# First full kernel: fused layer norm, decayed-memory attention in 32-step tiles and quantised FFN, hand-synchronised over five engines

A Trainium2 kernel in raw Bass, reviewed for correctness before it was run.

## The reference

~~~python
import numpy as np
import jax
import jax.numpy as jnp
def _softmax(x, axis=-1):
    return jax.nn.softmax(x, axis=axis)
def _gelu(x):
    return jax.nn.gelu(x, approximate=True)
def _silu(x):
    return jax.nn.silu(x)
def _sigmoid(x):
    return jax.nn.sigmoid(x)
def _layernorm(x, axis=-1, eps=1e-05):
    m = jnp.mean(x, axis=axis, keepdims=True)
    v = jnp.var(x, axis=axis, keepdims=True)
    return (x - m) / jnp.sqrt(v + eps)
def _scatter_add(tgt, idx, src, axis=0):
    return tgt.at[idx].add(src)
def _segment_sum(src, seg, n):
    return jax.ops.segment_sum(src, seg, n)
kernel_name = 'mk_recurrent_d1_jaxref_r2_b293b9'
def setup_inputs(seed: int=0):
    np.random.seed(seed)
    _w = jnp.asarray
    def _L0_attn_setup():
        import jax, jax.numpy as jnp
        import numpy as np
        HIDDEN = 512
        MEM = 128
        DECAY = 0.99
        def _reference_tuple_inner(x, Wq, Wk, Wv, Wo, gate, M0):
            b = x.shape[0]
            q = jnp.einsum('bsh,mh->bsm', x, Wq)
            k = jnp.einsum('bsh,mh->bsm', x, Wk)
            v = jnp.einsum('bsh,mh->bsm', x, Wv)
            qT = jnp.swapaxes(q, 0, 1)
            kT = jnp.swapaxes(k, 0, 1)
            vT = jnp.swapaxes(v, 0, 1)
            def step(M, qkv):
                q_t, k_t, v_t = qkv
                r_t = q_t @ M.T
                outer = v_t.T @ k_t / b
                M_new = DECAY * M + outer
                return (M_new, r_t)
            _, rT = jax.lax.scan(step, M0, (qT, kT, vT))
            retrieved = jnp.swapaxes(rT, 0, 1)
            output = jnp.einsum('bsm,hm->bsh', retrieved, Wo)
            gate_value = jax.nn.sigmoid(gate)
            return (output * gate_value, gate_value)
        key = jax.random.key(seed)
        ks = jax.random.split(key, 6)
        x = jax.random.normal(ks[0], (4, 2048, HIDDEN), dtype=jnp.float32)
        scale = 0.02
        Wq = jax.random.normal(ks[1], (MEM, HIDDEN), dtype=jnp.float32) * scale
        Wk = jax.random.normal(ks[2], (MEM, HIDDEN), dtype=jnp.float32) * scale
        Wv = jax.random.normal(ks[3], (MEM, HIDDEN), dtype=jnp.float32) * scale
        Wo = jax.random.normal(ks[4], (HIDDEN, MEM), dtype=jnp.float32) * scale
        gate = jnp.zeros((1,), dtype=jnp.float32)
        M0 = jnp.zeros((MEM, MEM), dtype=jnp.float32)
        return {'x': x, 'Wq': Wq, 'Wk': Wk, 'Wv': Wv, 'Wo': Wo, 'gate': gate, 'M0': M0}
    _L0_attn_in = _L0_attn_setup()
    def _L0_ffn_setup():
        import jax, jax.numpy as jnp
        import numpy as np
        B, S, H, F, G = (8, 1024, 512, 2048, 128)
        EPS = 1e-05
        def _dequant(q, scales, g):
            K, N = q.shape
            w = (q.astype(jnp.float32) - 128.0).reshape(K // g, g, N) * scales[:, None, :]
            return w.reshape(K, N)
        key = jax.random.key(seed)
        ks = jax.random.split(key, 8)
        x = jax.random.normal(ks[0], (B, S, H), dtype=jnp.float32)
        ln_gamma = jnp.ones((H,), jnp.float32)
        ln_beta = jnp.zeros((H,), jnp.float32)
        fc1_q = jax.random.randint(ks[1], (H, F), 0, 128, dtype=jnp.int32)
        fc2_q = jax.random.randint(ks[2], (F, H), 0, 128, dtype=jnp.int32)
        fc1_scales = jax.random.uniform(ks[3], (H // G, F), jnp.float32) * 0.02 + 0.001
        fc2_scales = jax.random.uniform(ks[4], (F // G, H), jnp.float32) * 0.02 + 0.001
        fc1_bias = jax.random.normal(ks[5], (F,), jnp.float32) * 0.02
        fc2_bias = jax.random.normal(ks[6], (H,), jnp.float32) * 0.02
        return {'x': x, 'ln_gamma': ln_gamma, 'ln_beta': ln_beta, 'fc1_q': fc1_q, 'fc1_scales': fc1_scales, 'fc1_bias': fc1_bias, 'fc2_q': fc2_q, 'fc2_scales': fc2_scales, 'fc2_bias': fc2_bias}
    _L0_ffn_in = _L0_ffn_setup()
    _d = {'L0_attn_x': _L0_attn_in['x'], 'L0_attn_Wq': _L0_attn_in['Wq'], 'L0_attn_Wk': _L0_attn_in['Wk'], 'L0_attn_Wv': _L0_attn_in['Wv'], 'L0_attn_Wo': _L0_attn_in['Wo'], 'L0_attn_gate': _L0_attn_in['gate'], 'L0_attn_M0': _L0_attn_in['M0'], 'L0_ffn_ln_gamma': _L0_ffn_in['ln_gamma'], 'L0_ffn_ln_beta': _L0_ffn_in['ln_beta'], 'L0_ffn_fc1_q': _L0_ffn_in['fc1_q'], 'L0_ffn_fc1_scales': _L0_ffn_in['fc1_scales'], 'L0_ffn_fc1_bias': _L0_ffn_in['fc1_bias'], 'L0_ffn_fc2_q': _L0_ffn_in['fc2_q'], 'L0_ffn_fc2_scales': _L0_ffn_in['fc2_scales'], 'L0_ffn_fc2_bias': _L0_ffn_in['fc2_bias']}
    _x0 = _d['L0_attn_x']
    _d['L0_attn_x'] = jax.random.normal(jax.random.fold_in(jax.random.key(seed), 1), (4, 2048, 512), dtype=_x0.dtype)
    del _x0
    return _d
def reference(L0_attn_x, L0_attn_Wq, L0_attn_Wk, L0_attn_Wv, L0_attn_Wo, L0_attn_gate, L0_attn_M0, L0_ffn_ln_gamma, L0_ffn_ln_beta, L0_ffn_fc1_q, L0_ffn_fc1_scales, L0_ffn_fc1_bias, L0_ffn_fc2_q, L0_ffn_fc2_scales, L0_ffn_fc2_bias):
    def _L0_attn_ref(x, Wq, Wk, Wv, Wo, gate, M0):
        import jax, jax.numpy as jnp
        import numpy as np
        HIDDEN = 512
        MEM = 128
        DECAY = 0.99
        def _reference_tuple_inner(x, Wq, Wk, Wv, Wo, gate, M0):
            b = x.shape[0]
            q = jnp.einsum('bsh,mh->bsm', x, Wq)
            k = jnp.einsum('bsh,mh->bsm', x, Wk)
            v = jnp.einsum('bsh,mh->bsm', x, Wv)
            qT = jnp.swapaxes(q, 0, 1)
            kT = jnp.swapaxes(k, 0, 1)
            vT = jnp.swapaxes(v, 0, 1)
            def step(M, qkv):
                q_t, k_t, v_t = qkv
                r_t = q_t @ M.T
                outer = v_t.T @ k_t / b
                M_new = DECAY * M + outer
                return (M_new, r_t)
            _, rT = jax.lax.scan(step, M0, (qT, kT, vT))
            retrieved = jnp.swapaxes(rT, 0, 1)
            output = jnp.einsum('bsm,hm->bsh', retrieved, Wo)
            gate_value = jax.nn.sigmoid(gate)
            return (output * gate_value, gate_value)
        return _reference_tuple_inner(x, Wq, Wk, Wv, Wo, gate, M0)[0]
    def _L0_ffn_ref(x, ln_gamma, ln_beta, fc1_q, fc1_scales, fc1_bias, fc2_q, fc2_scales, fc2_bias):
        import jax, jax.numpy as jnp
        import numpy as np
        B, S, H, F, G = (8, 1024, 512, 2048, 128)
        EPS = 1e-05
        def _dequant(q, scales, g):
            K, N = q.shape
            w = (q.astype(jnp.float32) - 128.0).reshape(K // g, g, N) * scales[:, None, :]
            return w.reshape(K, N)
        residual = x
        mu = jnp.mean(x, axis=-1, keepdims=True)
        var = jnp.mean(jnp.square(x - mu), axis=-1, keepdims=True)
        h = (x - mu) * jax.lax.rsqrt(var + EPS) * ln_gamma + ln_beta
        hf = h.reshape(-1, H)
        w1 = _dequant(fc1_q, fc1_scales, G)
        y = hf @ w1 + fc1_bias
        y = jax.nn.silu(y)
        w2 = _dequant(fc2_q, fc2_scales, G)
        z = y @ w2 + fc2_bias
        return residual + 0.5 * z.reshape(residual.shape)
    x = L0_attn_x
    xn = _layernorm(x, axis=-1)
    s = _L0_attn_ref(xn, L0_attn_Wq, L0_attn_Wk, L0_attn_Wv, L0_attn_Wo, L0_attn_gate, L0_attn_M0)
    g = _silu(_L0_ffn_ref(xn, L0_ffn_ln_gamma, L0_ffn_ln_beta, L0_ffn_fc1_q, L0_ffn_fc1_scales, L0_ffn_fc1_bias, L0_ffn_fc2_q, L0_ffn_fc2_scales, L0_ffn_fc2_bias))
    x = x + s * g
    return x
_drawn_inputs = setup_inputs
def setup_inputs(seed=0):
    import zlib
    import numpy as np
    out = dict(_drawn_inputs(seed))
    spreads = {'L0_attn_M0': (0.0, 0.1), 'L0_ffn_ln_gamma': (1.0, 0.2), 'L0_ffn_ln_beta': (0.0, 0.1)}
    factors = {}
    for name, (base, spread) in spreads.items():
        noise = np.random.default_rng([zlib.crc32(name.encode()), seed]).standard_normal(out[name].shape)
        drawn = base * np.exp(spread * noise) if base else spread * noise
        out[name] = jnp.asarray(drawn.astype(out[name].dtype))
    for name, factor in factors.items():
        out[name] = (out[name] * factor).astype(out[name].dtype)
    return out
~~~

## The kernel

A first version; none has passed the check yet.

The kernel computes both layer norms, the recurrent memory read, the dequantised two-layer FFN, the SiLU gate and the residual in one pass over 16 chunks of 128 time steps. The recurrence is turned into masked matmuls over tiles of 32 steps by 4 batch rows, with the decay folded into q, k and the mask. FFN and q/k/v projection products run as fp16 high and low parts with power-of-two scales, derived from the data except for `G_SCALE`. A fixed schedule of 64 slots per chunk interleaves FFN matmuls with attention side jobs, and every hand-over is a counted semaphore.

~~~python
from contextlib import ExitStack
import numpy as np
import concourse.bass as bass
from concourse import mybir
F32 = mybir.dt.float32
F16 = mybir.dt.float16
I32 = mybir.dt.int32
ALU = mybir.AluOpType
ACT = mybir.ActivationFunctionType
AX = mybir.AxisListType
P = 128
EPS = 1e-5
DECAY = float(np.float32(0.99))
ZERO_POINT = 128.0
G_SCALE = 1024.0
TOP = 2.0 ** 14
ROW_STEPS = 10
TINY = 1e-30
EXACT_Q = 1920.0
SIDE = {}
for _i in range(4):
    for _n, _job in enumerate(("qkv", "qkt", "scores", "read", "wo")):
        SIDE[12 * _i + 2 * _n] = (_job, _i)
for _k in range(4):
    SIDE[48 + 4 * _k] = ("turn", _k)
SIDE_BANK = {e: n % 2 for n, e in enumerate(sorted(SIDE))}
BEFORE_IN_BANK = {e: sorted(SIDE)[n - 2] for n, e in enumerate(sorted(SIDE))}
def build(nc, x, wqkv, wo, gate, m0, gamma, beta, q1, s1, b1, q2, s2, s2_flat, b2, out):
    B, S, H = x.shape
    M = m0.shape[0]
    F = q1.shape[1]
    KC = H // P
    FB = F // P
    TAU = P // B
    NT = 4
    T = NT * P
    STEPS_T = NT * TAU
    NCH = S // STEPS_T
    QKV = 3 * M
    DECAY_TILE = DECAY ** TAU
    assert KC == NT == 4 and FB == 16 and NCH % 2 == 0 and M == P
    ctx = ExitStack()
    with ctx:
        def sb(name, shape, dt):
            return ctx.enter_context(nc.sbuf_tensor(name, shape, dt))
        def sem(name):
            return ctx.enter_context(nc.semaphore(name))
        q1_sb = sb("q1_sb", [P, KC, 4, 2, T], F16)
        w2_sb = sb("w2_sb", [P, FB, 2, H], F16)
        q1_in_sb = q1_sb[:].rearrange("p g n t c -> p g n (t c)").bitcast(I32)
        q2_in_sb = w2_sb[:].rearrange("p j t h -> p j (t h)").bitcast(I32)
        wqkv_hi = sb("wqkv_hi", [P, KC, QKV], F16)
        wqkv_lo = sb("wqkv_lo", [P, KC, QKV], F16)
        wo_sb = sb("wo_sb", [P, H], F32)
        par = sb("par", [P, 2 * KC + FB + 2 * FB * KC], F32)
        gamma_c = par[:, 0:KC]
        beta_c = par[:, KC:2 * KC]
        b1_c = par[:, 2 * KC:2 * KC + FB]
        s1_c = par[:, 2 * KC + FB:2 * KC + FB + FB * KC]
        s2_c = par[:, 2 * KC + FB + FB * KC:]
        gate_c = sb("gate_c", [P, 2], F32)
        b2_half = sb("b2_half", [P, H], F32)
        quarter_tops = sb("quarter_tops", [P, 4], F32)
        tops = sb("tops", [P, 6], F32)
        all_tops = sb("all_tops", [P, 6], F32)
        w2_tops = sb("w2_tops", [P, 2], F32)
        all_w2_tops = sb("all_w2_tops", [P, 2], F32)
        bound = sb("bound", [P, 5], F32)
        pow2 = sb("pow2", [P, 5], F32)
        up = sb("up", [P, 5], F32)
        up_h, up_wqkv, up_q1, up_y, up_w2 = (up[:, n:n + 1] for n in range(5))
        mix = sb("mix", [P, 4], F32)
        gamma_s = sb("gamma_s", [P, KC], F32)
        beta_s = sb("beta_s", [P, KC], F32)
        s1_s = sb("s1_s", [P, KC * FB], F32)
        q1_shift = sb("q1_shift", [P, 1], F32)
        w2_up = sb("w2_up", [P, 1], F32)
        z_down = sb("z_down", [P, 1], F32)
        slow_q1 = sb("slow_q1", [P, 1], I32)
        tau_i = sb("tau_i", [P, 2], I32)
        tau_c = sb("tau_c", [P, 2], F32)
        tau_row = sb("tau_row", [P, P], I32)
        decay_c = sb("decay_c", [P, 2], F32)
        powers = sb("powers", [P, 3], F32)
        in_c = sb("in_c", [P, 3], F32)
        ident = sb("ident", [P, P], F32)
        mask = sb("mask", [P, P], F32)
        half_neg = sb("half_neg", [P, 2, NT], F32)
        xt = sb("xt", [P, 2, NT, H], F32)
        g_rows = sb("g_rows", [P, NT, H], F32)
        pre = sb("pre", [P, NT, H], F32)
        s_rows = sb("s_rows", [P, NT, H], F32)
        g_hi = sb("g_hi", [P, KC, T], F16)
        g_lo = sb("g_lo", [P, KC, T], F16)
        h_full = sb("h_full", [P, 2, T], F32)
        h_hi = sb("h_hi", [P, 2, KC, T], F16)
        h_lo = sb("h_lo", [P, 2, KC, T], F16)
        acc = sb("acc", [P, 2, T], F32)
        y_full = sb("y_full", [P, 2, T], F32)
        y_hi = sb("y_hi", [P, 4, T], F16)
        y_lo = sb("y_lo", [P, 4, T], F16)
        qkv = sb("qkv", [P, 2, QKV], F32)
        qk_t = sb("qk_t", [P, 2 * P], F32)
        s_mask = sb("s_mask", [P, P], F32)
        r_t = sb("r_t", [P, P], F32)
        mem_t = sb("mem_t", [P, M], F32)
        fin = sb("fin", [P, 2, H], F32)
        out_sb = sb("out_sb", [P, 2, H], F32)
        wide = sb("wide", [P, 2, T], F32)
        wqkv_in = pre[:].rearrange("p i h -> p (i h)")[:, 0:KC * QKV].rearrange("p (k n) -> p k n", k=KC)
        s2_row = out_sb
        stat6 = sb("stat6", [P, NT, 6], F32)
        mv = sb("mv", [P, 2, NT, 2], F32)
        rs = sb("rs", [P, 2, NT], F32)
        nmr = sb("nmr", [P, 2, NT], F32)
        gs = sb("gs", [P, 2, NT], F32)
        v2 = sb("v2", [P, 4, NT], F32)
        row_c = sb("row_c", [P, 2, 3, NT], F32)
        blk = [ctx.enter_context(nc.psum_tensor(f"blk{n}", [P, T], F32)) for n in range(2)]
        side = [ctx.enter_context(nc.psum_tensor(f"side{n}", [P, T], F32)) for n in range(2)]
        z = [ctx.enter_context(nc.psum_tensor(f"z{n}", [P, H], F32)) for n in range(NT)]
        par_in, wq_in, wo_in, m_in, gate_in, b2_in = (
            sem(n) for n in ("par_in", "wq_in", "wo_in", "m_in", "gate_in", "b2_in"))
        q1_in = [sem(f"q1_in{n}") for n in range(4)]
        q2_in = [sem(f"q2_in{n}") for n in range(4)]
        s2_in = [sem(f"s2_in{n}") for n in range(2)]
        x_in = [sem(f"x_in{n}") for n in range(2)]
        dve_link, pool_link = sem("dve_link"), sem("pool_link")
        gate_done, wo_gated = sem("gate_done"), sem("wo_gated")
        tops_done, all_tops_done = sem("tops_done"), sem("all_tops_done")
        w2_tops_done, all_w2_tops_done = sem("w2_tops_done"), sem("all_w2_tops_done")
        h_scales, s1_scaled, q1_scale, wqkv_split = (
            sem(n) for n in ("h_scales", "s1_scaled", "q1_scale", "wqkv_split"))
        ident_done, tau_made, tau_done, decay_done, in_c_done = (
            sem(n) for n in ("ident_done", "tau_made", "tau_done", "decay_done", "in_c_done"))
        b2_halved = sem("b2_halved")
        slow_known = sem("slow_known")
        q1_wide, q1_hi_done, q1_done = sem("q1_wide"), sem("q1_hi_done"), sem("q1_done")
        w2_quarter, row_c_done = sem("w2_quarter"), sem("row_c_done")
        w2_wide, w2_hi_done, w2_done = sem("w2_wide"), sem("w2_hi_done"), sem("w2_done")
        blk_done = sem("blk_done")
        acc_first = sem("acc_first")
        acc_done = sem("acc_done")
        silu_done = sem("silu_done")
        y_hi_done = sem("y_hi_done")
        y_lo_done = sem("y_lo_done")
        ffn2_done = sem("ffn2_done")
        z_done = sem("z_done")
        fin_done = sem("fin_done")
        fin_silu = sem("fin_silu")
        fin_mul = sem("fin_mul")
        out_done = sem("out_done")
        stored = [sem(f"stored{n}") for n in range(2)]
        bn_done = sem("bn_done")
        mv_done = sem("mv_done")
        rows_step = sem("rows_step")
        rows_done = sem("rows_done")
        g_done = sem("g_done")
        turn_done = sem("turn_done")
        turn_act = sem("turn_act")
        g_lo_done = sem("g_lo_done")
        h_hi_done = sem("h_hi_done")
        h_done = sem("h_done")
        qkv_done = sem("qkv_done")
        qkv_out = sem("qkv_out")
        qkt_done = sem("qkt_done")
        qkt_out = sem("qkt_out")
        scores_done = sem("scores_done")
        masked = sem("masked")
        read_done = sem("read_done")
        r_out = sem("r_out")
        mem_done = sem("mem_done")
        wo_done = sem("wo_done")
        s_out = sem("s_out")
        pre_act = sem("pre_act")
        pre_done = sem("pre_done")
        block = ctx.enter_context(nc.Block())
        def wait(eng, s, count):
            if not (isinstance(count, int) and count <= 0):
                eng.wait_ge(s, count)
        def each_chunk(eng, body):
            body(0, 0, 1, True, False)
            with eng.Fori(0, NCH // 2 - 1) as it:
                body(it * 2 + 1, 1, it + 2, False, False)
                body(it * 2 + 2, 0, it + 2, False, False)
            body(NCH - 1, 1, 0, False, True)
        @block.sync
        def _(sp):
            def load_x(c, parity):
                for b in range(B):
                    sp.dma_start(xt[b * TAU:(b + 1) * TAU, parity, :, :],
                                 x[b, bass.ds(c * STEPS_T, STEPS_T), :].rearrange("(i t) h -> t i h", t=TAU)
                                 ).then_inc(x_in[parity], 16)
            def store(c, i):
                sp.wait_ge(out_done, 4 * c + i + 1)
                for b in range(B):
                    sp.dma_start(out[b, bass.ds(c * STEPS_T + i * TAU, TAU), :],
                                 out_sb[b * TAU:(b + 1) * TAU, i % 2, :]).then_inc(stored[i % 2], 16)
            load_x(0, 0)
            sp.dma_start(wqkv_in, wqkv).then_inc(wq_in, 16)
            for n in range(4):
                sp.dma_start(q1_in_sb[:, :, n, :], q1.rearrange("(g p) (n c) -> n p g c", p=P, n=4)[n]
                             ).then_inc(q1_in[n], 16)
            sp.dma_start(wo_sb[:], wo).then_inc(wo_in, 16)
            sp.dma_start(mem_t[:], m0).then_inc(m_in, 16)
            for n in range(4):
                sp.dma_start(q2_in_sb[:, 4 * n:4 * n + 4, :], q2.rearrange("(n j p) h -> n p j h", n=4, p=P)[n]
                             ).then_inc(q2_in[n], 16)
            load_x(1, 1)
            for j in range(FB):
                if j >= 2:
                    sp.wait_ge(w2_wide, j - 1)
                sp.dma_start(s2_row[:, j % 2, :], s2[j, :].partition_broadcast(P)).then_inc(s2_in[j % 2], 16)
            def body(c, parity, loads, first, last):
                if not first:
                    for i in range(NT):
                        store(c - 1, i)
                    if not last:
                        load_x(c + 1, 1 - parity)
            each_chunk(sp, body)
            for i in range(NT):
                store(NCH - 1, i)
            for n in range(2):
                sp.wait_ge(stored[n], 64 * 2 * NCH)
        @block.tensor
        def _(pe):
            def bank_free(c, e):
                before = BEFORE_IN_BANK[e]
                job, i = SIDE[before]
                c_before = c if before < e else c - 1
                if job == "turn":
                    c_before = c_before + 1
                read, per_job = {"qkv": (qkv_out, 3), "qkt": (qkt_out, 1), "scores": (masked, 1),
                                 "read": (mem_done, 1), "wo": (s_out, 1), "turn": (g_lo_done, 1)}[job]
                pe.wait_ge(read, per_job * (4 * c_before + i + 1))
            def turn(c, k, bank):
                if k == 0:
                    pe.wait_ge(g_done, 4 * c + 4)
                for i in range(NT):
                    mm = pe.transpose(side[bank][:, i * P:(i + 1) * P], g_rows[:, i, k * P:(k + 1) * P], ident[:])
                mm.then_inc(turn_done, 1)
            def run_side(c, e):
                job, i = SIDE[e]
                bank = side[SIDE_BANK[e]]
                bank_free(c, e)
                if job == "turn":
                    turn(c + 1, i, SIDE_BANK[e])
                elif job == "qkv":
                    if i == 0:
                        pe.wait_ge(g_lo_done, 4 * c + 4)
                    rows = slice(i * P, (i + 1) * P)
                    for k in range(KC):
                        for n, (a, w) in enumerate(((g_hi, wqkv_hi), (g_lo, wqkv_hi), (g_hi, wqkv_lo))):
                            mm = pe.matmul(bank[:, 0:QKV], a[:, k, rows], w[:, k, :],
                                           start=(k == 0 and n == 0), stop=(k == KC - 1 and n == 2))
                    mm.then_inc(qkv_done, 1)
                elif job == "qkt":
                    pe.wait_ge(qkv_out, 3 * (4 * c + i + 1))
                    pe.transpose(bank[:, 0:P], qkv[:, i % 2, 0:M], ident[:])
                    pe.transpose(bank[:, P:2 * P], qkv[:, i % 2, M:2 * M], ident[:]).then_inc(qkt_done, 1)
                elif job == "scores":
                    pe.wait_ge(qkt_out, 4 * c + i + 1)
                    pe.matmul(bank[:, 0:P], qk_t[:, P:2 * P], qk_t[:, 0:P], start=True, stop=True
                              ).then_inc(scores_done, 1)
                elif job == "read":
                    pe.wait_ge(masked, 4 * c + i + 1)
                    wait(pe, mem_done, 4 * c + i)
                    pe.matmul(bank[:, 0:P], mem_t[:], qk_t[:, 0:P], start=True, stop=False)
                    pe.matmul(bank[:, 0:P], qkv[:, i % 2, 2 * M:3 * M], s_mask[:], start=False, stop=True)
                    pe.matmul(bank[:, P:2 * P], qkv[:, i % 2, M:2 * M], qkv[:, i % 2, 2 * M:3 * M],
                              start=True, stop=True).then_inc(read_done, 1)
                elif job == "wo":
                    pe.wait_ge(r_out, 4 * c + i + 1)
                    pe.matmul(bank[:], r_t[:], wo_sb[:], start=True, stop=True).then_inc(wo_done, 1)
            def ffn1(c, parity, j, g, slow, first):
                e = 4 * j + g
                if g == 2:
                    pe.wait_ge(acc_first, 16 * c + j + 1)
                elif g == 3:
                    pe.wait_ge(acc_done, 48 * c + 3 * j + 1)
                else:
                    wait(pe, acc_done, 48 * c + 3 * (j - 1) + 2 + g)
                if j == 0:
                    pe.wait_ge(h_done, 4 * c + g + 1)
                if first:
                    pe.wait_ge(q1_done, 4 * (j // 4) + g + 1)
                terms = [(0, h_hi), (0, h_lo)] + ([(1, h_hi)] if slow else [])
                for n, (w, a) in enumerate(terms):
                    mm = pe.matmul(blk[e % 2][:], q1_sb[:, g, j // 4, w, j % 4 * P:(j % 4 + 1) * P], a[:, parity, g, :],
                                   start=(n == 0), stop=(n == len(terms) - 1))
                mm.then_inc(blk_done, 1)
            def ffn2(c, j, i, first):
                if i == 0:
                    pe.wait_ge(y_lo_done, 16 * c + j + 1)
                    if first:
                        pe.wait_ge(w2_done, j + 1)
                if j == 0:
                    wait(pe, fin_done, 4 * (c - 1) + i + 1)
                rows = slice(i * P, (i + 1) * P)
                for n, (a, w) in enumerate(((y_hi, 0), (y_lo, 0), (y_hi, 1))):
                    mm = pe.matmul(z[i][:], a[:, j % 4, rows], w2_sb[:, j, w, :],
                                   start=(j == 0 and n == 0), stop=(j == FB - 1 and n == 2))
                if j == FB - 1:
                    mm.then_inc(z_done, 1)
                elif i == NT - 1:
                    mm.then_inc(ffn2_done, 1)
            def all_chunks(slow):
                def body(c, parity, loads, first, last):
                    for j in range(FB):
                        for g in range(KC):
                            e = 4 * j + g
                            ffn1(c, parity, j, g, slow, first)
                            if j >= 2:
                                ffn2(c, j - 2, g, first)
                            elif not first:
                                ffn2(c - 1, j + FB - 2, g, False)
                            if e in SIDE and not (last and SIDE[e][0] == "turn"):
                                run_side(c, e)
                each_chunk(pe, body)
                for j in (FB - 2, FB - 1):
                    for i in range(NT):
                        ffn2(NCH - 1, j, i, False)
            pe.wait_ge(ident_done, 2)
            for k in range(KC):
                if k >= 2:
                    pe.wait_ge(g_lo_done, k - 1)
                turn(0, k, k % 2)
            pe.wait_ge(wqkv_split, 1)
            pe.wait_ge(wo_gated, 1)
            pe.wait_ge(m_in, 16)
            pe.wait_ge(slow_known, 1)
            slow = pe.value_load(slow_q1[0:1, 0:1], min_val=0, max_val=1)
            with pe.If(slow > 0):
                all_chunks(True)
            with pe.Else():
                all_chunks(False)
        @block.scalar
        def _(act):
            for n, src in enumerate((gamma, beta, b1, s1, s2_flat)):
                act.dma_start((gamma_c, beta_c, b1_c, s1_c, s2_c)[n], src).then_inc(par_in, 16)
            act.dma_start(gate_c[:, 0:1], gate.partition_broadcast(P)).then_inc(gate_in, 16)
            act.dma_start(b2_half[:], b2.partition_broadcast(P)).then_inc(b2_in, 16)
            act.wait_ge(gate_in, 16)
            act.activation(gate_c[:, 1:2], gate_c[:, 0:1], ACT.Sigmoid).then_inc(gate_done, 1)
            def turned(c, k, bank):
                act.wait_ge(turn_done, 4 * c + k + 1)
                wait(act, qkv_done, 4 * c)
                act.activation(g_hi[:, k, :], side[bank][:], ACT.Copy).then_inc(turn_act, 1)
                wait(act, h_done, 4 * c + k - 1)
                act.activation(h_full[:, k % 2, :], side[bank][:], ACT.Identity,
                               bias=beta_s[:, k:k + 1], scale=gamma_s[:, k:k + 1]).then_inc(turn_act, 1)
            def side_out(c, parity, e):
                job, i = SIDE[e]
                bank = side[SIDE_BANK[e]]
                if job == "turn":
                    turned(c + 1, i, SIDE_BANK[e])
                elif job == "qkv":
                    act.wait_ge(qkv_done, 4 * c + i + 1)
                    act.wait_ge(row_c_done, c + 1)
                    wait(act, read_done, 4 * c + i - 1)
                    for n in range(3):
                        act.activation(qkv[:, i % 2, n * M:(n + 1) * M], bank[:, n * M:(n + 1) * M], ACT.Copy,
                                       scale=row_c[:, parity, n, i:i + 1]).then_inc(qkv_out, 1)
                elif job == "qkt":
                    act.wait_ge(qkt_done, 4 * c + i + 1)
                    wait(act, read_done, 4 * c + i)
                    act.activation(qk_t[:], bank[:, 0:2 * P], ACT.Copy).then_inc(qkt_out, 1)
                elif job == "read":
                    act.wait_ge(read_done, 4 * c + i + 1)
                    wait(act, wo_done, 4 * c + i)
                    act.activation(r_t[:], bank[:, 0:P], ACT.Copy).then_inc(r_out, 1)
                elif job == "wo":
                    act.wait_ge(wo_done, 4 * c + i + 1)
                    wait(act, fin_mul, 4 * (c - 1) + i + 1)
                    act.activation(s_rows[:, i, :], bank[:], ACT.Copy).then_inc(s_out, 1)
            def first_block(c, j):
                act.wait_ge(blk_done, 64 * c + 4 * j + 1)
                wait(act, silu_done, 16 * c + j - 1)
                act.activation(acc[:, j % 2, :], blk[0][:], ACT.Identity, bias=b1_c[:, j:j + 1],
                               scale=s1_s[:, j:j + 1]).then_inc(acc_first, 1)
            def silu(c, j):
                act.wait_ge(acc_done, 48 * c + 3 * j + 3)
                wait(act, y_lo_done, 16 * c + j - 1)
                act.activation(y_full[:, j % 2, :], acc[:, j % 2, :], ACT.Silu).then_inc(silu_done, 1)
                act.wait_ge(silu_done, 16 * c + j + 1)
                if j >= 4:
                    act.wait_ge(ffn2_done, 15 * c + j - 3)
                elif j == 3:
                    wait(act, z_done, 4 * c)
                else:
                    wait(act, ffn2_done, 15 * (c - 1) + j + FB - 3)
                act.activation(y_hi[:, j % 4, :], y_full[:, j % 2, :], ACT.Copy, scale=up_y
                               ).then_inc(y_hi_done, 1)
            def gate_silu(c, i):
                act.wait_ge(fin_done, 4 * c + i + 1)
                act.activation(fin[:, i % 2, :], fin[:, i % 2, :], ACT.Silu).then_inc(fin_silu, 1)
            def xn(c, parity, i):
                wait(act, fin_done, 4 * (c - 1) + i + 1)
                act.activation(pre[:, i, :], xt[:, parity, i, :], ACT.Identity, bias=nmr[:, parity, i:i + 1],
                               scale=rs[:, parity, i:i + 1]).then_inc(pre_act, 1)
            def body(c, parity, loads, first, last):
                for j in range(FB):
                    for g in range(KC):
                        e = 4 * j + g
                        if g == 0:
                            first_block(c, j)
                        if e - 1 in SIDE and SIDE[e - 1][0] != "scores" and not (last and SIDE[e - 1][0] == "turn"):
                            side_out(c, parity, e - 1)
                        if g == 2 and j >= 1:
                            silu(c, j - 1)
                        elif g == 2 and not first:
                            silu(c - 1, FB - 1)
                        if not first and 6 <= e < 6 + NT:
                            gate_silu(c - 1, e - 6)
                        if 16 <= e < 16 + 2 * NT and e % 2 == 0:
                            xn(c, parity, (e - 16) // 2)
            act.wait_ge(h_scales, 1)
            for k in range(KC):
                turned(0, k, k % 2)
            act.wait_ge(q1_scale, 1)
            for n in range(FB):
                if n >= 2:
                    act.wait_ge(q1_done, n - 1)
                act.activation(wide[:, n % 2, :], q1_in_sb[:, n % 4, n // 4, :], ACT.Identity,
                               bias=q1_shift[:, 0:1], scale=up_q1).then_inc(q1_wide, 1)
            act.wait_ge(wo_in, 16)
            act.wait_ge(gate_done, 1)
            act.activation(wo_sb[:], wo_sb[:], ACT.Copy, scale=gate_c[:, 1:2]).then_inc(wo_gated, 1)
            act.wait_ge(s1_scaled, 1)
            each_chunk(act, body)
            silu(NCH - 1, FB - 1)
            for i in range(NT):
                gate_silu(NCH - 1, i)
        @block.vector
        def _(dve):
            def stats(c, parity, i, loads):
                if i == 0:
                    dve.wait_ge(x_in[parity], 64 * loads)
                dve.bn_stats(stat6[:, i, :], xt[:, parity, i, :]).then_inc(bn_done, 1)
            def moments(c, parity, i):
                dve.wait_ge(bn_done, 4 * c + i + 1)
                dve.bn_aggr(mv[:, parity, i, :], stat6[:, i, :]).then_inc(mv_done, 1)
            def normalise(c, parity, i):
                if i == 0:
                    dve.wait_ge(rows_done, c + 1)
                    wait(dve, turn_done, 4 * c)
                dve.tensor_scalar(g_rows[:, i, :], xt[:, parity, i, :], mv[:, parity, i, 0:1],
                                  gs[:, parity, i:i + 1], ALU.subtract, ALU.mult).then_inc(g_done, 1)
            def turned_low(c, k, bank):
                dve.wait_ge(turn_act, 2 * (4 * c + k + 1))
                dve.tensor_tensor(g_lo[:, k, :], side[bank][:], g_hi[:, k, :], ALU.subtract
                                  ).then_inc(g_lo_done, 1)
            def side_out(c, e):
                job, i = SIDE[e]
                bank = side[SIDE_BANK[e]]
                if job == "turn":
                    turned_low(c + 1, i, SIDE_BANK[e])
                elif job == "scores":
                    dve.wait_ge(scores_done, 4 * c + i + 1)
                    wait(dve, read_done, 4 * c + i)
                    dve.tensor_tensor(s_mask[:], bank[:, 0:P], mask[:], ALU.mult).then_inc(masked, 1)
                elif job == "read":
                    dve.wait_ge(r_out, 4 * c + i + 1)
                    wait(dve, mem_done, 4 * c + i)
                    dve.scalar_tensor_tensor(mem_t[:], mem_t[:], DECAY_TILE, bank[:, P:2 * P], ALU.mult, ALU.add
                                             ).then_inc(mem_done, 1)
            def add_block(c, j, g):
                dve.wait_ge(blk_done, 64 * c + 4 * j + g + 1)
                if g == 1:
                    dve.wait_ge(acc_first, 16 * c + j + 1)
                else:
                    dve.wait_ge(acc_done, 48 * c + 3 * j + g - 1)
                dve.scalar_tensor_tensor(acc[:, j % 2, :], blk[g % 2][:], s1_s[:, g * FB + j:g * FB + j + 1],
                                         acc[:, j % 2, :], ALU.mult, ALU.add).then_inc(acc_done, 1)
            def y_low(c, j):
                dve.wait_ge(y_hi_done, 16 * c + j + 1)
                dve.scalar_tensor_tensor(y_lo[:, j % 4, :], y_full[:, j % 2, :], up_y, y_hi[:, j % 4, :],
                                         ALU.mult, ALU.subtract).then_inc(y_lo_done, 1)
            def finish(c, i, last=False):
                dve.wait_ge(z_done, 4 * c + i + 1)
                dve.wait_ge(pre_done, 4 * c + i + 1)
                if i >= 2 or last:
                    dve.wait_ge(out_done, 4 * c + i - 1)
                dve.scalar_tensor_tensor(fin[:, i % 2, :], z[i][:], z_down[:, 0:1], pre[:, i, :],
                                         ALU.mult, ALU.add).then_inc(fin_done, 1)
            def w2_top(n):
                dve.wait_ge(q2_in[n], 16)
                dve.tensor_reduce(quarter_tops[:, n:n + 1], q2_in_sb[:, 4 * n:4 * n + 4, :], AX.XY, ALU.max,
                                  apply_absolute_value=True).then_inc(w2_quarter, 1)
            def w2_all_tops():
                dve.wait_ge(w2_quarter, 4)
                dve.tensor_reduce(w2_tops[:, 0:1], quarter_tops[:], AX.X, ALU.max)
                dve.tensor_reduce(w2_tops[:, 1:2], s2_c, AX.X, ALU.max, apply_absolute_value=True
                                  ).then_inc(w2_tops_done, 1)
            def w2_scale():
                dve.wait_ge(all_w2_tops_done, 1)
                link(dve.tensor_scalar(mix[:, 0:1], all_w2_tops[:, 0:1], ZERO_POINT, 0.5, ALU.add, ALU.mult))
                link(dve.tensor_scalar(bound[:, 4:5], mix[:, 0:1], all_w2_tops[:, 1:2], TINY, ALU.mult, ALU.max))
                power_of_two(slice(4, 5))
                link(dve.tensor_scalar(w2_up[:], up_w2, 0.5, None, ALU.mult))
                link(dve.tensor_scalar(z_down[:], pow2[:, 4:5], pow2[:, 3:4], 1.0 / (TOP * TOP), ALU.mult, ALU.mult))
            def w2_parts(j):
                dve.wait_ge(s2_in[j % 2], 16 * (j // 2 + 1))
                dve.scalar_tensor_tensor(wide[:, 0, :], q2_in_sb[:, j, :], -ZERO_POINT, s2_row[:, j % 2, :],
                                         ALU.add, ALU.mult).then_inc(w2_wide, 1)
                dve.wait_ge(w2_wide, j + 1)
                dve.tensor_scalar(w2_sb[:, j, 0, :], wide[:, 0, :], w2_up[:, 0:1], None, ALU.mult
                                  ).then_inc(w2_hi_done, 1)
                dve.wait_ge(w2_hi_done, j + 1)
                dve.scalar_tensor_tensor(w2_sb[:, j, 1, :], wide[:, 0, :], w2_up[:, 0:1], w2_sb[:, j, 0, :],
                                         ALU.mult, ALU.subtract).then_inc(w2_done, 1)
            def body(c, parity, loads, first, last):
                for j in range(FB):
                    for g in range(KC):
                        e = 4 * j + g
                        if g >= 1:
                            add_block(c, j, g)
                        if e - 1 in SIDE and SIDE[e - 1][0] in ("turn", "scores", "read") \
                                and not (last and SIDE[e - 1][0] == "turn"):
                            side_out(c, e - 1)
                        if g == 3 and j >= 1:
                            y_low(c, j - 1)
                        elif g == 3 and not first:
                            y_low(c - 1, FB - 1)
                        if not first and 5 <= e < 5 + NT:
                            finish(c - 1, e - 5)
                        if first and e < 4:
                            w2_top(e)
                        if first and e == 3:
                            w2_all_tops()
                        if first and e == 5:
                            w2_scale()
                        if first and e >= 5 and (e - 5) % 3 == 0 and (e - 5) // 3 < FB:
                            w2_parts((e - 5) // 3)
                        if not last:
                            if e in (24, 26, 28, 30):
                                stats(c + 1, 1 - parity, (e - 24) // 2, loads)
                            if e in (32, 33, 34, 35):
                                moments(c + 1, 1 - parity, e - 32)
                            if e in (42, 43, 44, 45):
                                normalise(c + 1, 1 - parity, e - 42)
            links = [0]
            def link(ins):
                links[0] += 1
                ins.then_inc(dve_link, 1)
                dve.wait_ge(dve_link, links[0])
            def power_of_two(n):
                link(dve.tensor_scalar(pow2[:, n].bitcast(I32), bound[:, n].bitcast(I32), 0x7F800000, None,
                                       ALU.bitwise_and))
                link(dve.reciprocal(up[:, n], pow2[:, n]))
                link(dve.tensor_scalar(up[:, n], up[:, n], TOP, None, ALU.mult))
            def top(n, src, axis=AX.X):
                return dve.tensor_reduce(tops[:, n:n + 1], src, axis, ALU.max, apply_absolute_value=True)
            for i in range(NT):
                stats(0, 0, i, 1)
            for i in range(NT):
                moments(0, 0, i)
            dve.wait_ge(par_in, 16 * 5)
            top(0, gamma_c)
            top(1, beta_c)
            top(2, s1_c)
            top(3, b1_c)
            dve.wait_ge(wq_in, 16)
            top(4, wqkv_in, AX.XY)
            for i in range(NT):
                normalise(0, 0, i)
            for n in range(4):
                dve.wait_ge(q1_in[n], 16)
                last = dve.tensor_reduce(quarter_tops[:, n:n + 1], q1_in_sb[:, :, n, :], AX.XY, ALU.max,
                                         apply_absolute_value=True)
            link(last)
            top(5, quarter_tops[:]).then_inc(tops_done, 1)
            dve.wait_ge(all_tops_done, 1)
            top_gamma, top_beta, top_s1, top_b1, top_wqkv, top_q1 = (all_tops[:, n:n + 1] for n in range(6))
            link(dve.scalar_tensor_tensor(bound[:, 0:1], top_gamma, float(H) ** 0.5, top_beta, ALU.mult, ALU.add))
            link(dve.tensor_copy(bound[:, 1:2], top_wqkv))
            link(dve.tensor_scalar(bound[:, 2:3], top_q1, ZERO_POINT, None, ALU.add))
            link(dve.tensor_scalar(mix[:, 0:1], top_gamma, top_beta, float(H), ALU.add, ALU.mult))
            link(dve.tensor_tensor(mix[:, 1:2], mix[:, 0:1], bound[:, 2:3], ALU.mult))
            link(dve.tensor_scalar(bound[:, 3:4], mix[:, 1:2], top_s1, top_b1, ALU.mult, ALU.add))
            link(dve.tensor_scalar(bound[:, 0:4], bound[:, 0:4], TINY, None, ALU.max))
            power_of_two(slice(0, 4))
            dve.tensor_scalar(gamma_s[:], gamma_c, up_h, 1.0 / G_SCALE, ALU.mult, ALU.mult)
            dve.tensor_scalar(beta_s[:], beta_c, up_h, None, ALU.mult).then_inc(h_scales, 1)
            dve.tensor_scalar(q1_shift[:], up_q1, -ZERO_POINT, None, ALU.mult).then_inc(q1_scale, 1)
            link(dve.tensor_scalar(slow_q1[:], top_q1, EXACT_Q, None, ALU.is_gt))
            dve.engine_nop().then_inc(slow_known, 1)
            for k in range(KC):
                turned_low(0, k, k % 2)
            link(dve.tensor_tensor(mix[:, 2:3], pow2[:, 0:1], pow2[:, 2:3], ALU.mult))
            dve.tensor_scalar(s1_s[:], s1_c, mix[:, 2:3], 1.0 / (TOP * TOP), ALU.mult, ALU.mult).then_inc(s1_scaled, 1)
            def q1_parts(slow):
                for n in range(FB):
                    g, quarter = n % 4, n // 4
                    dve.wait_ge(q1_wide, n + 1)
                    ins = dve.tensor_copy(q1_sb[:, g, quarter, 0, :], wide[:, n % 2, :])
                    if slow:
                        ins.then_inc(q1_hi_done, 1)
                        dve.wait_ge(q1_hi_done, n + 1)
                        ins = dve.tensor_tensor(q1_sb[:, g, quarter, 1, :], wide[:, n % 2, :],
                                                q1_sb[:, g, quarter, 0, :], ALU.subtract)
                    ins.then_inc(q1_done, 1)
            slow = dve.value_load(slow_q1[0:1, 0:1], min_val=0, max_val=1)
            with dve.If(slow > 0):
                q1_parts(True)
            with dve.Else():
                q1_parts(False)
            link(dve.tensor_scalar(wqkv_hi[:], wqkv_in, up_wqkv, None, ALU.mult))
            dve.scalar_tensor_tensor(wqkv_lo[:].rearrange("p k n -> p (k n)"), wqkv_in.rearrange("p k n -> p (k n)"),
                                     up_wqkv, wqkv_hi[:].rearrange("p k n -> p (k n)"), ALU.mult, ALU.subtract
                                     ).then_inc(wqkv_split, 1)
            dve.wait_ge(tau_made, 2)
            link(dve.tensor_scalar(tau_i[:, 1:2], tau_i[:, 0:1], TAU - 1, None, ALU.bitwise_and))
            link(dve.tensor_copy(tau_c[:, 0:1], tau_i[:, 1:2]))
            link(dve.tensor_scalar(tau_c[:, 1:2], tau_c[:, 0:1], -1.0, float(TAU - 1), ALU.mult, ALU.add))
            dve.tensor_scalar(mask[:], tau_row[:], tau_c[:, 0:1], 1.0 / DECAY_TILE, ALU.is_gt, ALU.mult
                              ).then_inc(tau_done, 1)
            dve.wait_ge(decay_done, 1)
            link(dve.tensor_scalar(mix[:, 3:4], pow2[:, 1:2], 1.0 / (TOP * G_SCALE), None, ALU.mult))
            dve.tensor_tensor(in_c[:, 0:1], powers[:, 0:1], mix[:, 3:4], ALU.mult)
            dve.tensor_scalar(in_c[:, 1:2], powers[:, 1:2], mix[:, 3:4], 1.0 / B, ALU.mult, ALU.mult)
            dve.tensor_copy(in_c[:, 2:3], mix[:, 3:4]).then_inc(in_c_done, 1)
            each_chunk(dve, body)
            y_low(NCH - 1, FB - 1)
            for i in range(NT):
                finish(NCH - 1, i, last=True)
        @block.gpsimd
        def _(pool):
            links = [0]
            def link(ins):
                links[0] += 1
                ins.then_inc(pool_link, 1)
                pool.wait_ge(pool_link, links[0])
            def rows(c, parity):
                pool.wait_ge(mv_done, 4 * c + 4)
                mean, var = mv[:, parity, :, 0], mv[:, parity, :, 1]
                t = [v2[:, n, :] for n in range(4)]
                count = [ROW_STEPS * c]
                def step(ins):
                    count[0] = count[0] + 1
                    ins.then_inc(rows_step, 1)
                    pool.wait_ge(rows_step, count[0])
                step(pool.tensor_scalar(t[0], var, EPS, None, ALU.add))
                step(pool.tensor_tensor(rs[:, parity, :], t[0], half_neg[:, 0, :], ALU.pow))
                step(pool.tensor_tensor(t[1], var, rs[:, parity, :], ALU.mult))
                step(pool.tensor_tensor(t[2], t[1], rs[:, parity, :], ALU.mult))
                step(pool.tensor_scalar(t[3], t[2], EPS, None, ALU.add))
                step(pool.tensor_tensor(t[0], t[3], half_neg[:, 0, :], ALU.pow))
                step(pool.tensor_tensor(t[1], t[3], half_neg[:, 1, :], ALU.pow))
                step(pool.tensor_tensor(t[2], t[0], rs[:, parity, :], ALU.mult))
                step(pool.tensor_scalar(gs[:, parity, :], t[2], G_SCALE, None, ALU.mult))
                step(pool.tensor_tensor(t[3], mean, rs[:, parity, :], ALU.mult))
                pool.tensor_scalar(nmr[:, parity, :], t[3], -1.0, None, ALU.mult).then_inc(rows_done, 1)
            def row_scales(c, parity):
                if isinstance(c, int) and c == 0:
                    pool.wait_ge(in_c_done, 1)
                for n in range(3):
                    last = pool.tensor_scalar(row_c[:, parity, n, :], v2[:, 1, :], in_c[:, n:n + 1], None, ALU.mult)
                last.then_inc(row_c_done, 1)
            def h_parts(c, parity, k):
                pool.wait_ge(turn_act, 2 * (4 * c + k + 1))
                if k == 0:
                    wait(pool, blk_done, 64 * (c - 1))
                pool.tensor_copy(h_hi[:, parity, k, :], h_full[:, k % 2, :]).then_inc(h_hi_done, 1)
                pool.wait_ge(h_hi_done, 4 * c + k + 1)
                pool.tensor_tensor(h_lo[:, parity, k, :], h_full[:, k % 2, :], h_hi[:, parity, k, :], ALU.subtract
                                   ).then_inc(h_done, 1)
            def add_b2(c, i):
                pool.wait_ge(pre_act, 4 * c + i + 1)
                pool.tensor_tensor(pre[:, i, :], pre[:, i, :], b2_half[:], ALU.add).then_inc(pre_done, 1)
            def output(c, parity, i):
                pool.wait_ge(fin_silu, 4 * c + i + 1)
                pool.wait_ge(s_out, 4 * c + i + 1)
                pool.tensor_tensor(fin[:, i % 2, :], fin[:, i % 2, :], s_rows[:, i, :], ALU.mult
                                   ).then_inc(fin_mul, 1)
                pool.wait_ge(fin_mul, 4 * c + i + 1)
                wait(pool, stored[i % 2], 64 * (2 * c + i // 2))
                pool.tensor_tensor(out_sb[:, i % 2, :], fin[:, i % 2, :], xt[:, parity, i, :], ALU.add
                                   ).then_inc(out_done, 1)
            def body(c, parity, loads, first, last):
                for e in range(64):
                    if not first and 7 <= e < 7 + NT:
                        output(c - 1, 1 - parity, e - 7)
                    if 17 <= e < 17 + 2 * NT and e % 2 == 1:
                        add_b2(c, (e - 17) // 2)
                    if not last and e == 36:
                        rows(c + 1, 1 - parity)
                        row_scales(c + 1, 1 - parity)
                    if not last and e - 2 in SIDE and SIDE[e - 2][0] == "turn":
                        h_parts(c + 1, 1 - parity, SIDE[e - 2][1])
            link(pool.memset(ident[:], 0.0))
            pool.affine_select(out=ident[:], in_=ident[:], compare_op=ALU.not_equal, fill=1.0, base=0,
                               pattern=[[-1, P]], channel_multiplier=1).then_inc(ident_done, 2)
            pool.memset(half_neg[:, 0, :], -0.5)
            pool.memset(half_neg[:, 1, :], 0.5)
            pool.memset(decay_c[:], DECAY)
            pool.iota(tau_i[:, 0:1], [[1, 1]], base=0, channel_multiplier=1).then_inc(tau_made, 1)
            pool.iota(tau_row[:], [[0, B], [1, TAU]], base=0, channel_multiplier=0).then_inc(tau_made, 1)
            rows(0, 0)
            pool.wait_ge(tops_done, 1)
            pool.partition_all_reduce(all_tops[:], tops[:], P, bass.bass_isa.ReduceOp.max).then_inc(all_tops_done, 1)
            for k in range(KC):
                h_parts(0, 0, k)
            pool.wait_ge(tau_done, 1)
            pool.tensor_tensor(powers[:, 0:2], decay_c[:], tau_c[:], ALU.pow).then_inc(decay_done, 1)
            row_scales(0, 0)
            pool.wait_ge(b2_in, 16)
            link(pool.tensor_scalar(b2_half[:], b2_half[:], 0.5, None, ALU.mult))
            pool.wait_ge(w2_tops_done, 1)
            pool.partition_all_reduce(all_w2_tops[:], w2_tops[:], P, bass.bass_isa.ReduceOp.max
                                      ).then_inc(all_w2_tops_done, 1)
            each_chunk(pool, body)
            for i in range(NT):
                output(NCH - 1, 1, i)
_INS = ["x", "wqkv", "wo", "gate", "m0", "gamma", "beta", "q1", "s1", "b1", "q2", "s2", "s2_flat", "b2"]
def kernel(L0_attn_x, L0_attn_Wq, L0_attn_Wk, L0_attn_Wv, L0_attn_Wo, L0_attn_gate, L0_attn_M0,
           L0_ffn_ln_gamma, L0_ffn_ln_beta, L0_ffn_fc1_q, L0_ffn_fc1_scales, L0_ffn_fc1_bias,
           L0_ffn_fc2_q, L0_ffn_fc2_scales, L0_ffn_fc2_bias):
    import concourse.bacc as bacc
    from concourse.bass_utils import run_bass_kernel_spmd
    def blocks(v):
        return np.asarray(v).reshape(-1, P).T
    wq, wk, wv = (np.asarray(w).T.reshape(-1, P, w.shape[0]).transpose(1, 0, 2)
                  for w in (L0_attn_Wq, L0_attn_Wk, L0_attn_Wv))
    s1 = np.asarray(L0_ffn_fc1_scales)
    values = {
        "x": L0_attn_x, "wqkv": np.concatenate([wq, wk, wv], axis=2), "wo": np.asarray(L0_attn_Wo).T,
        "gate": L0_attn_gate, "m0": np.asarray(L0_attn_M0).T, "gamma": blocks(L0_ffn_ln_gamma),
        "beta": blocks(L0_ffn_ln_beta), "q1": L0_ffn_fc1_q,
        "s1": s1.reshape(s1.shape[0], -1, P).transpose(2, 0, 1).reshape(P, -1),
        "b1": blocks(L0_ffn_fc1_bias), "q2": L0_ffn_fc2_q, "s2": L0_ffn_fc2_scales,
        "s2_flat": np.asarray(L0_ffn_fc2_scales).reshape(P, -1), "b2": L0_ffn_fc2_bias,
    }
    nc = bacc.Bacc("TRN2", target_bir_lowering=False, num_devices=1)
    arrays, args = {}, []
    for name in _INS:
        a = np.ascontiguousarray(values[name])
        arrays[f"in_{name}"] = a
        args.append(nc.dram_tensor(f"in_{name}", a.shape, mybir.dt.from_np(a.dtype), kind="ExternalInput").ap())
    out = nc.dram_tensor("out", L0_attn_x.shape, F32, kind="ExternalOutput").ap()
    build(nc, *args, out)
    return run_bass_kernel_spmd(nc, [arrays], core_ids=[0]).results[0]["out"]
~~~

## The check

The check is the build for the chip, then a run in the instruction-level simulator with its race detector on. The run must end, and the outputs must be finite and agree with the reference within bounds. The ways it can end:

A. it passes
B. a data race: two accesses to the same memory (SBUF, PSUM or DRAM) that nothing orders, a PSUM bank conflict among them
C. a semaphore race: a wait that different increments can meet, or an increment or clear that is not ordered with a wait and can change what the wait sees
D. deadlock or hang: instructions wait on each other for ever, whether the build finds the cycle, the simulator stops, or the run times out
E. NaN or inf turns up in an output or on the way
F. wrong values: finite, but they differ from the reference by more than the check allows
G. a read of memory that was never written or still holds another tile's data, or an access out of bounds
H. the build refuses the kernel: no space, an operand or instruction that the hardware rules do not allow, or a check of the builder such as low-precision accumulation
I. the chip stops the program with an error

## The review, before the run

**PSUM.** `blk`, `side` and `z` take 2+2+4 banks, which is all eight.
- `blk[e % 2]`: g=0 and g=1 wait for `acc_done` 3(j-1)+2 and 3(j-1)+3, g=2 for `acc_first` j+1, g=3 for `acc_done` 3j+1. Each is the reader two slots back.
- `side`: 24 jobs alternate banks, so slots 0 and 2 wrap to turns 56 and 60. `bank_free` turns that into `g_lo_done` 4c+3 and 4c+4, which the prologue turns also satisfy at c=0.
- In "read", DVE waits for `r_out`, so `mem_done` covers both the ACT and the DVE read.
- `z[i]` restarts only after `fin_done` 4(c-1)+i+1.
- No two engines share a bank without a wait. In "read", the second `start=True` comes after the first group has closed, and it clears written-bits, not data (the Trainium skill, "PSUM — Partial Sum Buffer").

**Rotating SBUF buffers.**
- `y_hi[j % 4]`: `ffn2_done` rises 15 times per chunk, because j=15 uses `z_done`. The three cases 15c+j-3, 4c and 15(c-1)+j+13 each name block j-4.
- `qkv[i % 2]` waits for `read_done` 4c+i-1; `qk_t` and `s_mask` wait for 4c+i.
- `h_hi[parity]` waits for `blk_done` 64(c-1), the end of chunk c-2.
- In the loop, `fin[0]` and `fin[1]` have no direct wait for i<2. `pre_done` comes from Pool's `add_b2`, which follows all of the earlier `output` calls in Pool order, so the write is ordered.
- `row_c` of the other parity has no direct guard. The chain `qkv_out`, `qkt_out`, `scores_done`, `mv_done` orders it.

**Aliases.**
- `q1_in_sb[:, g, n, :]` covers exactly the bytes of `q1_sb[:, g, n]`; ACT reads them before `q1_wide`, and DVE writes after it.
- `w2_sb` follows the same pattern through `w2_wide`.
- `wqkv_in` lies in `pre`. PE waits for `wqkv_split` before any chunk, so ACT's first `xn` comes later.
- `s2_row` is `out_sb`. The first `output` follows `fin_done`, which DVE raises after `w2_parts(15)` at slot 50.

**Same-engine read-after-write.** The skill page "VectorE: DVE Perf Modes" says program order alone is unsafe. DVE scalar chains go through `link`, moments wait for `bn_done`, and `acc` and `mem_t` wait on their own counters. Pool's `rows` has exactly ten `step` calls, matching `ROW_STEPS`. ACT waits for `silu_done` before `y_hi`.

**DMA counts.** One `load_x` gives 64. One `out_sb` store gives 64, two per slot per chunk, so the final wait of 2048 is right. Each new transfer on `x_in`, `s2_in` or `stored` is issued only after the previous full count was consumed. No partial count can satisfy a wait, the hazard described in "DMA: Bandwidth & Descriptors".

**Deadlock.** Slots 0 to 11 of a steady chunk close. PE slot 4 needs DVE slot 3 (`y_low`), which needs ACT slot 2. PE slot 11 needs `fin_done` from DVE slot 8, which needs Pool's second output and PE slot 7. In the prologue, Pool raises `row_c_done` before waiting for `w2_tops_done`, so DVE can reach slot 3. In chunk 0, `w2_parts(k)` at 5+3k precedes its use at 8+4k.

**Loop symbols.** Chunks 1 to 14 come from seven trips; `it + 2` counts loads correctly for both parities.

**Layout and maths.** k·qᵀ lies as [s, t], and the mask keeps t>s. Scores carry 0.99^(31+t-s), and `1.0 / DECAY_TILE` makes that t-s-1. `s1_s[:, g * FB + j]` matches the host transpose.

**Range.** Scaled fp16 values stay below 2^15. q1 becomes (q-128)·128, which is exact. All w2 entries are negative and `silu(y)` has a clearly positive mean, so z/2 is around minus several thousand. The gate is then about zero, and rounding hardly reaches the output. SiLU must return zero there, not NaN.

**Space and initialisation.** SBUF use is about 184 KB of roughly 208 KB. The unwritten low half of `q1_sb` is read only in the slow branch, which 127 < 1920 does not take.

**Least trust.** The builder's acceptance of less common forms: `then_inc(ident_done, 2)`, engine-level `If`/`Else` on `value_load`, `engine_nop`, `pow` on Pool, the integer mask `0x7F800000`, and many register-valued waits. Next come the orderings that rest only on transitive chains.

A 52%, B 10%, C 4%, D 5%, E 4%, F 3%, G 3%, H 18%, I 1%.

Forecast: A

## The result

The version passed the check.

## Why

The run passed build, race detector, termination and value comparison. No variant with a wait removed was run, so each slip below is reasoned from the code, not run.

**FFN1 banks.** `blk[e % 2]` alternates, and each matmul waits for the reader two slots back. For g=0 and g=1, `wait(pe, acc_done, 48 * c + 3 * (j - 1) + 2 + g)` names DVE's g=2 and g=3 of block j-1. For g=2, `acc_first` names ACT's g=0. For g=3, `acc_done` 48c+3j+1 names DVE's g=1. A count lower by one could let PE write a bank that is still being read; for g=1 only in the first chunk, because elsewhere FFN2's `y_lo_done` wait one slot earlier already covers it.

**Side banks.** Twenty-four jobs alternate over two banks. `bank_free` names the last reader: `mem_done` for "read", because DVE reads after `dve.wait_ge(r_out, 4 * c + i + 1)`, and `g_lo_done` for a turn, because DVE waits for both ACT reads with `2 * (4 * c + k + 1)`. Without the factor 2, DVE and ACT could read one bank together. Without `c_before + 1` for turns, slot 0 of chunk c would wait for `g_lo_done` 4(c-1)+3, a turn of the chunk before; there the qkv job's own wait for `g_lo_done` 4c+4 would still cover it.

**FFN2 ring.** `ffn2_done` rises 15 times a chunk because block 15 uses `z_done`. `silu` splits accordingly: 15c+j-3, `z_done` 4c, or 15(c-1)+j+13. Sixteen per chunk in that arithmetic would wait for a count not yet due, and PE, which needs the new block, could stall for ever.

**`fin`.** For i≥2, `dve.wait_ge(out_done, 4 * c + i - 1)` guards the slot. For i<2 in the loop, `pre_done` does it: Pool's `add_b2` stands at slots 17 to 23, after the outputs at 7 to 10. Moving `add_b2` ahead of `output` would remove that chain.

**Counters and loops.** `link` uses Python-time counts. It is called only in prologues and in `w2_scale`, under `first`, so no `Fori` trip repeats a constant target. Both branches of `q1_parts` raise `q1_done` sixteen times.

**Aliases.** A quarter of `q1` is 512 int32, exactly two runs of 512 fp16. ACT reads it into `wide` before DVE overwrites it, through `q1_wide`. For `w2_sb` DVE does both the read and the overwrite, ordered by `w2_wide`. `wqkv_in` lies in `pre`, and PE starts no chunk before `wqkv_split`, so ACT's first `xn` comes later.

**Decay.** q carries 0.99^t and k carries 0.99^(31-s). The mask's `1.0 / DECAY_TILE` leaves 0.99^(t-s-1), which is the reference's read before update. A mask with t≥s would include the current step.

**What stays open.** The values are weakly tested. `fc2_q` lies in 0 to 127, so every dequantised w2 entry is negative. By a rough estimate (not run), half of z is minus several thousand, SiLU gives zero, and the expected output is x. Errors in attention or FFN that leave z strongly negative and everything finite would probably pass. A NaN would not, since zero times NaN is NaN. The slow branch was built, but with these inputs `top_q1` is at most 127, below 1920, so it did not execute. Nothing printed shows how close the outputs were.

## On a chip

Speed, the chip's SiLU at inputs of minus several thousand, and Pool's `pow` are left open; nothing shown covers them. By the code, the slow q1 branch also stays unexercised on a chip unless an `fc1_q` entry exceeds 1920 in magnitude.

## The review in hindsight

The forecast was right. It was decided by counting each reused buffer back to its last reader, above all the 15-per-chunk `ffn2_done` and the wrap of the side banks, and by finding the transitive order for `fin` where no direct wait exists.

There are two flaws. "The unwritten low half of `q1_sb`" is not unwritten: the integer DMA covers both halves, as the review's own alias line says, so the half holds raw integer bits. The conclusion stands, since the fast branch never reads it.

The review also found that "the gate is then about zero, and rounding hardly reaches the output", but it did not say that the comparison can then tell little about the attention and FFN maths.

The 18% put on a build refusal had no particular rule behind it. The list of uncommon forms was a fair place for doubt, and the build accepted all of them.

## What to carry to other kernels

In a hand-synchronised kernel, write for every reused slot which increment marks its last reader, and recount where one block of a cycle signals a different semaphore. Where no direct wait exists, find the chain through another engine's program order, check that the increment at its end implies that the earlier access has finished, and treat that order as part of the synchronisation. Program order alone does not make a same-engine read-after-write safe on VectorE, ScalarE or GpSimd, nor does it order the completion of DMAs. Before trusting a value check, estimate whether the inputs let the computed branch reach the output at all.
